# A change to a kernel

A Trainium2 kernel in raw Bass. Each change is traced through the code before it is run; then its result is given, and at the end why.

## The inputs

From the reference program:

~~~python
kernel_name = 'mk_cond_resid_d4_seqx_r4_10edf6'
~~~

The reference program's inputs, by name, type and shape:

~~~text
x: float32 [32, 64, 512]
itok_Bx257_0_4111: int32 [32, 257]
itok_B_37_3939: int32 [32]
itok_B_0_7: int32 [32]
itok_B_0_3: int32 [32]
itok_B_0_6: int32 [32]
L0_cond_Wq: float32 [512, 512]
L0_cond_Wk: float32 [256, 512]
L0_cond_Wv: float32 [256, 512]
L0_cond_Wo: float32 [512, 512]
L0_cond_q_norm_scale: float32 [64]
L0_cond_k_norm_scale: float32 [64]
L0_cond_k_blocks: float32 [4112, 4, 16, 64]
L0_cond_v_blocks: float32 [4112, 4, 16, 64]
L1_cond_weights: float32 [8, 64, 64]
L2_cond_W_base: float32 [512, 512]
L2_cond_Wt: float32 [512, 512]
L2_cond_A: float32 [4, 16, 512]
L2_cond_B_w: float32 [4, 512, 16]
L2_cond_Wp: float32 [512, 512]
L2_cond_scaling: float32 [4]
L3_cond_W: float32 [512, 512]
L3_cond_A: float32 [8, 16, 512]
L3_cond_Bm: float32 [8, 512, 16]
L3_cond_scalings: float32 [8]
~~~

## The kernel

This version passes the check below. Parts that the changes do not touch are left out, as marked.

~~~python
import concourse.bass as bass
from concourse import mybir
from contextlib import ExitStack
import numpy as np
NB, NT, D = 32, 64, 512
G, HD = 4, 64
BLOCK, WINDOW, NSLOT = 16, 256, 257
NPOOL = 16 * NSLOT
TILES = NB // 2
C = D // 128
WS = 21
NW = 5
WK = WS * BLOCK
CH = 3
KP = WK // CH
# ... lines 16 to 28 left out
NE2, NE3, RANK = 4, 8, 16
# ... lines 30 to 75 left out
class Tile:
    def __init__(self, j, c, size=4):
        self.j, self.c, self.size = j, c, size
    def n(self, per, plus):
        return self.j * (self.size * per) + (per * self.c + plus)
    def part(self, u):
        return 2 * self.c + u
    def b(self, u, per, plus):
        return self.j * (2 * self.size * per) + (per * self.part(u) + plus)
    def ring(self, u, pieces):
        q, r = divmod(self.part(u), RING)
        return r, self.j * (16 * pieces) + 16 * pieces * (q + 1)
# ... lines 88 to 90 left out
def build(nc, xt, xtok, kvrows, wkv, wq, wo, qs, ks, w1, wb, wt, a2t, b2t, wpt, s2, w3, a3t, b3t, s3,
# ... lines 92 to 95 left out
    with ctx:
        def sb(name, shape, dt=f32):
            return ctx.enter_context(nc.sbuf_tensor(name, shape, dt))
        def sem(name):
            return ctx.enter_context(nc.semaphore(name))
# ... lines 101 to 103 left out
        def con(name, rows=128):
            k, c, w = CONST[name]
            return cst[k][0:rows, c:c + w]
        ident = con("ident")
# ... lines 108 to 132 left out
        scl2, scl3 = sb("scl2", [128, 1]), sb("scl3", [128, 1])
# ... lines 134 to 154 left out
        xt_s = [sb("xt_s0", [128, C, 128])]
# ... lines 156 to 166 left out
        m23_s = [sb(f"m23_{w}", [128, C, 512], f32r) for w in ("hi", "lo")]
        wq_s = [sb(f"wq_{w}", [128, C, 512], f32r) for w in ("hi", "lo")]
        xq_s = [sb(f"xq_{w}", [128, C, 128], f32r) for w in ("hi", "lo")]
        wo_s = [sb(f"wo_{w}", [128, C, 512], f32r) for w in ("hi", "lo")]
        qt_s = sb("qt_s", [128, 512])
        early_ctx = ctx.enter_context(ExitStack())
        def early(name, shape, dt=f32):
            return early_ctx.enter_context(nc.sbuf_tensor(name, shape, dt))
# ... lines 175 to 182 left out
        def setup(name, shape, dt=f32):
            return setup_ctx.enter_context(nc.sbuf_tensor(name, shape, dt))
        ang = setup("ang", [128, TILES, 32])
        turns = setup("turns", [128, TILES, 32])
        rest = setup("rest", [128, TILES, 32])
# ... lines 188 to 193 left out
        wb_s = early("wb_s", [128, C, 512])
        w3_s = early("w3_s", [128, C, 512])
        b3_s = early("b3_s", [128, 512])
        a3_s = early("a3_s", [128, C, 128])
        down2_s = early("down2_s", [128, NE2, C, RANK])
        down3_s = early("down3_s", [128, NE3, C, RANK])
        up2t_s = early("up2t_s", [128, C, 2, 64])
        up2_s = early("up2_s", [128, 512])
        cross = early("cross", [128, 64])
        cross_s = early("cross_s", [128, NE3, 64])
        a2_s = early("a2_s", [128, C, 64])
        xk_s = [[early(f"xk_{w}{i}", [128, C, 128], f32r) for w in ("hi", "lo")] for i in range(2)]
        early_ctx.close()
        windows_more = sb("windows_more", [128, 4 * CH * 512])
        kv_s = [w[0:KP, CH * 512 * i:CH * 512 * (i + 1)].rearrange("p (c n) -> p c n", c=CH)
                for w in (windows, windows_more) for i in range(4)]
# ... lines 210 to 225 stand in the diff
        ob = [ctx.enter_context(nc.psum_tensor(f"ob{i}", [128, 512], f32)) for i in range(2)]
        names = """l_const l_few l_late l_index padded sel_mm l_table l_kvc l_kv l_scale l_wt l_wpt l_wb l_w3 l_ab3 l_w1 l_scl l_picks
            blank set_dve blk_ready tab_ready sin_done slot_ready scale_ready qtab_ready
            blkd_ready blkrow_mm blkrow_ev covered same_ready later_ready lose_mm wcode_ready win_mm rows_ready
            idx_mm idx_ready down2_mm down2_ev down3_mm down3_ev up2t_mm up2t_ev up2_mm up2_ev cross_mm cross_ev cross_ready
            wb_ident w3_ident w1_ident m23_mm m23_hi m23_lo b3_scaled up_mm up_ev up_stored tabs_stored split_hi split_lo
            wkv_hi wkv_lo xk_hi xk_lo ka_mm k_sq k_copied k_ms k_rstd k_t2 k_n k_rot
            wo_begun q_mm q_sq q_ss q_ms q_rstd q_n q_t2 q_rot qt_mm qt_ready l_xq xq_hi xq_lo
# ... lines 234 to 236 left out
        S = {n: sem(n) for n in names}
# ... lines 238 to 245 left out
        def wait_alone(eng, *waits):
            waits = [(sem, v if isinstance(v, int) else eng.snap(eng.to_reg(v)))
                     for sem, v in waits if not isinstance(v, int) or v > 0]
            if waits:
                eng.wait_ge(S["l_const"], 16)
# ... lines 251 to 257 stand in the diff
            tab, wave = ((costab, cosx), (costab, cosx), (sintab, nsinx), (sintab, sinx))[n]
            scale = nscale[w][:, 32 * (a ^ b):32 * (a ^ b) + 32].unsqueeze(1).to_broadcast([128, TILES, 32])
            return eng.tensor_tensor(tab[w][:, :, 32 * b:32 * b + 32], wave[:], scale, ALU.mult)
        @block.sync
        def _(sp):
            def load_xt(n, i):
                sp.dma_start(xt_s[i][:], xt[n]).then_inc(l_xt[i], 16)
# ... lines 265 to 279 left out
            late_pieces = [(w[:, c], src[:, c], name) for c in range(C) for w, src, name in ((wb_s, wb, "l_wb"), (w3_s, w3, "l_w3"))]
            late_pieces += [(a3_s[:], a3t, "l_ab3"), (b3_s[:], b3t, "l_ab3")]
            for n in range(TILES):
                if n < TILES - 4:
# ... lines 284 to 292 left out
                if n == TILES - 3:
                    sp.wait_ge(S["xk_lo"], TILES - 3 - SPLIT_A)
                    sp.dma_start(xt_s[0][:], xt[1]).then_inc(S["l_xq"], 16)
# ... lines 296 to 308 left out
            sp.dma_start(w1_tab.rearrange("s a b -> a s b"), w1_s[:]).then_inc(S["tabs_stored"], 16)
            sp.wait_ge(S["down2_ev"], 1)
            sp.dma_start(down2_tab.rearrange("e p c r -> p e c r"), down2_s[:]).then_inc(S["tabs_stored"], 16)
            sp.wait_ge(S["b3_scaled"], 1)
            sp.dma_start(up3_tab, b3_s[:]).then_inc(S["tabs_stored"], 16)
            def store_up_tables():
                for e in range(NE3 // 2):
                    sp.wait_ge(S["up_ev"], e + 1)
                    sp.dma_start(up2_tab[128 * e:128 * e + 128], up_s[e][:]).then_inc(S["up_stored"], 16)
                sp.wait_ge(S["up_stored"], 16 * NE3 // 2)
            def load_xq(n, before):
                after(sp, S["xq_lo"], before)
                sp.dma_start(xt_s[0][:], xt[n]).then_inc(S["l_xq"], 16)
            def load_picked(t, layer=True, up=True):
                i = t.c % 2
                for u in range(2):
                    n = t.n(2, u)
                    s, e2, e3 = (sp.value_load(picks_s[0:1, n + NB * k:n + NB * k + 1] if isinstance(n, int)
                                               else picks_s[0:1, bass.ds(n + NB * k, 1)], min_val=0, max_val=most)
                                 for k, most in enumerate((7, NE2 - 1, NE3 - 1)))
# ... lines 329 to 332 left out
                    if up:
                        for p in (32 * u, 64 + 32 * u):
                            sp.dma_start(up_sel[i][p:p + 16], up2_tab[bass.ds(e3 * 64 + e2 * 16, 16)]).then_inc(l_pick["up"][i], 16)
                            sp.dma_start(up_sel[i][p + 16:p + 32], up3_tab[bass.ds(e3 * 16, 16)]).then_inc(l_pick["up"][i], 16)
# ... lines 337 to 339 left out
            def tile(t, first, stores, more):
                if first:
                    sp.wait_ge(S["down3_ev"], 1)
                    sp.dma_start(down3_tab.rearrange("e p c r -> p e c r"), down3_s[:]).then_inc(S["tabs_stored"], 16)
                    sp.wait_ge(S["l_picks"], 16)
                    sp.wait_ge(S["tabs_stored"], 64)
                    load_picked(t, up=False)
# ... lines 347 to 352 stand in the diff
                    store_up_tables()
                if stores:
                    store_out(t.n(1, -2), t.n(1, -1))
                after(sp, S["out_mm"], t.n(1, -1))
                load_picked(t, layer=not first)
            tile(Tile(0, 0, 2), True, False, True)
            tile(Tile(0, 1, 2), False, False, True)
            tile(Tile(0, 2, 2), False, True, True)
            for j in range(TILES // 2 - 3):
                for c in (3, 4):
                    tile(Tile(j, c, 2), False, True, True)
            tile(Tile(0, TILES - 3, 2), False, True, True)
            tile(Tile(0, TILES - 2, 2), False, True, False)
            tile(Tile(0, TILES - 1, 2), False, True, False)
            store_out(TILES - 2, TILES - 1)
            store_out(TILES - 1, TILES)
            sp.wait_ge(S["stored"], 16 * (TILES + 1))
        @block.gpsimd
        def _(pool):
# ... lines 372 to 378 left out
            P = nc.gpsimd
            pool.wait_ge(S["slot_ready"], 1)
            P.indirect_dma_start(blk_i[:], None, table, bass.IndirectOffsetOnAxis(ap=first_slot[:], axis=0),
                                 bounds_check=NB * NSLOT - WS, oob_is_err=False).then_inc(S["l_table"], 16)
            pool.wait_ge(S["l_table"], 16)
            P.tensor_copy(blk[:, 0:WS], blk_i[:]).then_inc(S["blk_ready"], 1)
            pool.wait_ge(S["blk_ready"], 1)
            pool.wait_ge(S["padded"], 1)
# ... lines 387 to 398 stand in the diff
                src = idx_all[:, n:n + 1, :] if isinstance(n, int) else idx_all[:, bass.ds(n, 1), :]
                nc.gpsimd.tensor_copy(idx_b[i][:], src.rearrange("p a k -> p (a k)")).then_inc(S["idx_copied"], 1)
            kvpairs = kvrows.rearrange("(n a) f -> n (a f)", a=2)
            def gather_pair(t, u, k):
                r, done = t.ring(u + k, 2)
# ... lines 404 to 407 left out
            def gather_single(t, u, k):
                r, done = t.ring(u + k, 2)
                nc.gpsimd.indirect_dma_start(
                    kv_s[r][:, 2, :], None, kvrows, bass.IndirectOffsetOnAxis(ap=idx_b[r][:, CH:CH + 1], axis=0),
                    bounds_check=NPOOL * BLOCK - 1, oob_is_err=False).then_inc(kv_old[r], 16)
            def gather_new(t, u, k, chunks=range(CH)):
                r, done = t.ring(u + k, CH)
# ... lines 415 to 418 left out
            t0 = Tile(0, 0)
            for n in range(13):
                root("k", 4, n + 1)
                if n == 10:
                    pool.wait_ge(S["l_w1"], 16)
                    P.tensor_tensor(w1_s[:], w1_s[:], con("ident", 64)[:, 0:64].unsqueeze(1).to_broadcast([64, 8, 64]),
                                    ALU.add).then_inc(S["w1_ident"], 1)
            pool.wait_ge(S["idx_ready"], 1)
            for k in range(6):
                copy_index(t0, 0, k)
            root("k", 4, 14)
            pool.wait_ge(S["idx_copied"], 6)
            gather_pair(t0, 0, 0)
# ... lines 432 to 439 stand in the diff
                r, done = t.ring(u + k, 2)
                wait_alone(pool, (kv_old[r], done))
                gather_new(t, u, k, chunks)
            def slots(t, left):
# ... lines 444 to 467 left out
            for i in range(4):
                pool.wait_ge(kv_stored[i], 16 * TILES // 4)
            lay_over(t0, 0, 0)
            root("q", 8, 1)
            lay_over(t0, 0, 1)
            pool.wait_ge(S["up2t_mm"], 1)
            pool.wait_ge(S["split_lo"], STAGES)
            pool.wait_ge(S["qtab_ready"], 1)
            gather_pair(t0, 0, 2)
# ... lines 477 to 485 stand in the diff
            gather_single(t0, 0, 4)
            slots(t0, NB)
            for j in range(3):
                for c in range(1, 5):
                    slots(Tile(j, c), 8)
            for c in range(1, 3):
                slots(Tile(3, c), 8 - 2 * c)
        @block.scalar
        def _(act):
# ... lines 495 to 500 left out
            for d, s in ((scl2[0:64], s2), (scl2[64:128], s2), (scl3[:], s3)):
                act.dma_start(d, s).then_inc(S["l_scl"], 16)
            act.dma_start(picks_s[:], picks).then_inc(S["l_picks"], 16)
            def key_copy(n):
# ... lines 505 to 507 left out
                nc.scalar.activation(kvo[i][:], gb[n % 2][:], ACT.Copy).then_inc(S["k_copied"], 1)
            def xk_high(n):
                act.wait_ge(l_xt[n % 4], 16 * (n // 4) + 16)
                after(act, S["ka_mm"], n - 1 if n >= SPLIT_A + 2 else 0)
                nc.scalar.activation(xk_s[n % 2][0][:], xt_s[n % 4][:], ACT.Copy).then_inc(S["xk_hi"], 1)
# ... lines 513 to 524 left out
            def square(n, bank):
                act.wait_ge(S["q_mm"], n)
                nc.scalar.activation(nr["q"]["sq"][0][:], bank[:].rearrange("p (h d) -> p h d", h=8),
                                     ACT.Square).then_inc(S["q_sq"], 1)
            def queries(n, used, bank):
                act.wait_ge(S["qt_mm"], n)
                after(act, S["s_mm"], used)
                nc.scalar.activation(qt_s[:], bank[:], ACT.Copy).then_inc(S["qt_ready"], 1)
            HW = BLOCKS * NB // 2
            def evac(dst, src, ready, done):
                act.wait_ge(S[ready], 1)
                nc.scalar.activation(dst, src, ACT.Copy).then_inc(S[done], 1)
            brow = blkrow[:].rearrange("p s b -> p (s b)")
            def split_high(i):
                act.wait_ge(l_stage[i % STAGES], 16 * (i // STAGES + 1))
                nc.scalar.activation(splits[i][0], stage[i % STAGES][:], ACT.Copy).then_inc(S["split_hi"], 1)
            def xq_high(count, src, ready):
                act.wait_ge(S["l_xq"], 16 * count if isinstance(count, int) else ready)
                after(act, S["q_mm"], count - 1)
                nc.scalar.activation(xq_s[0][:], src[:], ACT.Copy).then_inc(S["xq_hi"], 1)
            def m23_high(c, bank):
                act.wait_ge(S["m23_mm"], c + 1)
                nc.scalar.activation(m23_s[0][:, c], bank[:], ACT.Copy).then_inc(S["m23_hi"], 1)
            key_square(0)
            key_square(1)
            for n in range(2, TILES):
                key_copy(n)
                if n >= SPLIT_A - 2 and n + 2 < TILES:
                    xk_high(n + 2)
                key_square(n)
                if n < 2 + C:
                    nc.scalar.activation(m23_s[0][:, n - 2], wkv_s[:, n - 2], ACT.Copy).then_inc(S["wkv_hi"], 1)
                if n == 4:
                    for i in range(2):
                        evac(brow[:, HW * i:HW * i + HW], ob[i][0:NB, 0:HW], "blkrow_mm", "blkrow_ev")
# ... lines 560 to 563 left out
                if n == 12:
                    evac(idx_all[:], tb[0][0:KP, 0:(2 + CH) * NB].rearrange("p (k b) -> p b k", b=NB), "idx_mm", "idx_ready")
            evac(down2_s[:].rearrange("p e c r -> p c e r"),
                 ob[0][:, 0:256].rearrange("p (c e r) -> p c e r", c=C, e=NE2), "down2_mm", "down2_ev")
            evac(up2t_s[:], ob[1][:, 0:256].rearrange("p (c r) -> p c r", c=C).unsqueeze(2).to_broadcast([128, C, 2, 64]),
# ... lines 569 to 582 stand in the diff
                    after(act, S["s_mm"], t.b(u, 4, 4 * (k - 1) + 2 * p + 2))
                    nc.scalar.activation(kt_s[p][:], tb[p][:, 0:WK], ACT.Copy).then_inc(S["kt_ev"], 1)
            def exps(t, u, k, g):
                i = (t.part(u) + k) % 2
                act.wait_ge(S["negs_ready"], t.b(u, 4, 4 * k + g + 1))
                after(act, S["pt_mm"], t.b(u, 4, 4 * (k - 2) + g + 1))
                nc.scalar.activation(prob[i][:, g, :], neg_s[:, g, :], ACT.Exp, bias=negmax[:, g:g + 1], scale=-1.0,
                                     accum_out=psum_p[i][:, g:g + 1]).then_inc(S["exp_done"], 1)
            def probs_t(t, u, g):
                act.wait_ge(S["pt_mm"], t.b(u, 4, g + 1))
                after(act, S["pv_mm"], t.b(u, 2, g // 2 - 1))
                nc.scalar.activation(pt_s[g][:], tb[g % 2][0:KP, 0:CH * 128].rearrange("p (c q) -> p c q", c=CH),
                                     ACT.Copy).then_inc(S["pt_ev"], 1)
            def attn_out(t, u):
                act.wait_ge(S["pv_mm"], t.b(u, 2, 2))
                after(act, S["wo_mm"], t.n(1, 0))
                nc.scalar.activation(ot_s[0][:, :, 64 * u:64 * u + 64],
                                     ob[u][:, 0:256].rearrange("p (k t) -> p k t", k=4), ACT.Copy).then_inc(S["ot_hi"], 1)
            def copy_bank(src, dst, ready, value, done):
                act.wait_ge(S[ready], value)
                nc.scalar.activation(dst, src, ACT.Copy).then_inc(S[done], 1)
            def layer1(t):
                act.wait_ge(S["l1_mm"], t.n(1, 0))
                for u in range(2):
                    last = nc.scalar.activation(x2t[:, :, 64 * u:64 * u + 64],
                                                (gb, ob)[u][1][:, 0:256].rearrange("p (c t) -> p c t", c=C), ACT.Copy)
# ... lines 609 to 611 left out
            def layer3(t):
                act.wait_ge(S["out_mm"], t.n(1, 0))
                act.wait_ge(S["stored"], t.n(16, 0))
                nc.scalar.activation(xo[:], gb[0][:], ACT.Copy).then_inc(S["xo_ready"], 1)
            def tile(t, first, last, more):
                if not first:
                    exps(t, 0, 0, 2)
# ... lines 619 to 638 stand in the diff
                exps(t, 0, 1, 2)
# ... lines 640 to 645 stand in the diff
                    xq_high(t.n(1, 3), xt_s[0], t.n(16, 48))
                probs_t(t, 1, 2)
                probs_t(t, 1, 3)
                if not first:
                    layer3(t)
                if not last:
                    exps(t, 1, 1, 0)
                    exps(t, 1, 1, 1)
                attn_out(t, 1)
                if not last:
                    keys(t, 1, 2)
# ... lines 657 to 669 stand in the diff
                for c in range(1, 5):
                    tile(Tile(j, c), False, False, True)
            tile(Tile(3, 1), False, False, True)
            tile(Tile(3, 2), False, False, False)
            tile(Tile(3, 3), False, True, False)
            end = Tile(4, 0)
# ... lines 676 to 679 left out
        def _(dve):
# ... lines 681 to 692 left out
            link(V.tensor_scalar(pos[:], pos[:], con("tpos"), None, ALU.add))
            inv = con("inv").unsqueeze(1).to_broadcast([128, TILES, 32])
            link(V.tensor_tensor(ang[:], pos[:].unsqueeze(2).to_broadcast([128, TILES, 32]), inv, ALU.mult))
            MAGIC = 1.5 * 2.0 ** 23
            link(V.tensor_scalar(turns[:], ang[:], float(1.0 / (2.0 * np.pi)), MAGIC, ALU.mult, ALU.add))
# ... lines 698 to 706 left out
            V.tensor_scalar(turns[:], turns[:], -1.0, float(np.pi / 2), ALU.mult, ALU.add).then_inc(S["tab_ready"], 1)
# ... lines 708 to 717 left out
            V.scalar_tensor_tensor(code[:], wt_tok[:], con("code", NB), cover[:], ALU.add, ALU.mult).then_inc(S["covered"], 1)
# ... lines 719 to 723 left out
            V.tensor_scalar(nscale["k"][:], nscale["k"][:], 1.0, None, ALU.add).then_inc(S["scale_ready"], 1)
# ... lines 725 to 729 left out
            def norm_rotate(w, h, src, dst, tab, value, sq, gate=None, before=None, midway=None, between=None):
                def done(step):
                    return S[w + "_" + step]
                k = nr[w]
                dve.wait_ge(done("sq"), value)
# ... lines 735 to 737 left out
                else:
                    V.reduce_sum(ss, k["sq"][sq][:], AX).then_inc(done("ss"), 1)
                    dve.wait_ge(done("ss"), value)
                V.tensor_scalar(k["ms"][:], ss, 1.0 / HD, 1e-6, ALU.mult, ALU.add).then_inc(done("ms"), 1)
# ... lines 742 to 749 left out
                V.tensor_tensor(k["t2"][:, :, 32:64], src[:, :, 0:32], sin[:, :, 32:64].to_broadcast([128, h, 32]),
                                ALU.mult).then_inc(done("t2"), 1)
                if midway:
                    midway()
                dve.wait_ge(done("t2"), value)
                V.tensor_tensor(k["t1"][:], k["t1"][:], k["t2"][:], ALU.add).then_inc(done("n"), 1)
# ... lines 756 to 759 left out
                dve.wait_ge(done("rstd"), value)
                dve.wait_ge(done("n"), value)
                V.tensor_tensor(dst, k["t1"][:], k["rstd"][:].unsqueeze(2).to_broadcast([128, h, 64]),
                                ALU.mult).then_inc(done("rot"), 1)
# ... lines 764 to 769 left out
            def xk_low(n):
                hi, lo = xk_s[n % 2]
                dve.wait_ge(S["xk_hi"], n - SPLIT_A + 1)
                V.tensor_tensor(lo[:], xt_s[n % 4][:], hi[:].bitcast(f32), ALU.subtract).then_inc(S["xk_lo"], 1)
            def split_low(i):
                hi, lo, _ = splits[i]
                dve.wait_ge(S["split_hi"], i + 1)
                V.tensor_tensor(lo, stage[i % STAGES][:], hi.bitcast(f32), ALU.subtract).then_inc(S["split_lo"], 1)
            def split_xq(count, src):
                dve.wait_ge(S["xq_hi"], count)
                V.tensor_tensor(xq_s[1][:], src[:], xq_s[0][:].bitcast(f32), ALU.subtract).then_inc(S["xq_lo"], 1)
            def query_tile(t, plus, before, midway, between, bank):
                norm_rotate("q", 8, bank[:].rearrange("p (h d) -> p h d", h=8), qrot[:].rearrange("p (h d) -> p h d", h=8),
                            t.n(1, plus), t.n(1, plus + 1), 0, before=before, midway=midway, between=between,
                            gate=lambda: after(dve, S["qt_mm"], t.n(1, plus)))
            def index_rows():
# ... lines 786 to 794 left out
                for k, parity in ((1, "even"), (2, "odd")):
                    V.tensor_scalar(pair_rows[:, :, k, :], fresh_rows[:, PAIR_Q[0]:PAIR_Q[-1] + 1, :], con(parity), None, ALU.mult)
                V.tensor_copy(single_rows[:, :, 1, :], fresh_rows[:, SINGLE_Q[0]:, :]).then_inc(S["rows_ready"], 1)
            def m23_low(c, bank):
                dve.wait_ge(S["m23_hi"], c + 1)
                V.tensor_tensor(m23_s[1][:, c], bank[:], m23_s[0][:, c].bitcast(f32), ALU.subtract).then_inc(S["m23_lo"], 1)
# ... lines 801 to 810 left out
            V.tensor_tensor(later[:], same[:, :, (WS - NW) * NB:WS * NB], con("order", NB).rearrange("p (j e) -> p j e", j=NW),
                            ALU.mult).then_inc(S["later_ready"], 1)
# ... lines 813 to 817 left out
            V.scalar_tensor_tensor(wcode[:, 0:NW * BLOCK], tb[0][0:NB, 0:NW * BLOCK], 0.0, code[:], ALU.is_equal, ALU.mult).then_inc(S["wcode_ready"], 1)
            wkv_low(3)
            key_tile(5)
            key_tile(6)
            xk_low(SPLIT_A)
            key_tile(7)
# ... lines 824 to 855 stand in the diff
                col = (lambda a: a[:, n:n + 1]) if isinstance(n, int) else (lambda a: a[:, bass.ds(n, 1)])
                V.scalar_tensor_tensor(m[:], con("diff"), col(band), con("diff"), ALU.subtract, ALU.mult).then_inc(S["mask_band"], 1)
                dve.wait_ge(S["mask_band"], t.b(u, 1, k + 1))
                V.tensor_scalar(m[:], m[:], col(limit), -NEG, ALU.is_gt, ALU.mult).then_inc(S["mask_ready"], 1)
            def scores(t, u, k, heads=range(G)):
                dve.wait_ge(S["mask_ready"], t.b(u, 1, k + 1))
                for g in heads:
                    wait_alone(dve, (S["s_mm"], t.b(u, 4, 4 * k + g + 1)),
                               (S["exp_done"], t.b(u, 4, 4 * (k - 1) + g + 1)))
                    V.tensor_tensor_reduce(out=neg_s[:, g, :], in0=sbk[g % 2][:, 0:WK], in1=mask[(t.part(u) + k) % 2][:],
                                           scale=-1.0 / 16, scalar=3.0e38, op0=ALU.add, op1=ALU.min,
                                           accum_out=negmax[:, g:g + 1]).then_inc(S["negs_ready"], 1)
# ... lines 868 to 871 left out
            def norm(t, u, k, heads):
                i = (t.part(u) + k) % 2
                dve.wait_ge(S["rinv_ready"], t.b(u, 2, 2 * k + heads[0] // 2 + 1))
                for g in heads:
                    V.tensor_scalar(prob[i][:, g, :], prob[i][:, g, :], rinv[i][:, g:g + 1], None, ALU.mult).then_inc(S["prob_ready"], 1)
            def attn_residual(t):
                dve.wait_ge(S["wo_mm"], t.n(1, 0))
                dve.wait_ge(S["l_xtok"], t.n(16, 0))
                V.tensor_tensor(x1[:], gb[1][:], xtok_s[:], ALU.add).then_inc(S["x1_ready"], 1)
# ... lines 881 to 883 left out
            def split_attn(t, u):
                dve.wait_ge(S["ot_hi"], t.b(u, 1, 1))
                V.tensor_tensor(ot_s[1][:, :, 64 * u:64 * u + 64], ob[u][:, 0:256].rearrange("p (k t) -> p k t", k=4),
                                ot_s[0][:, :, 64 * u:64 * u + 64].bitcast(f32), ALU.subtract).then_inc(S["ot_lo"], 1)
            def own_ranks(t):
                dve.wait_ge(S["z_mm"], t.n(1, 0))
                V.tensor_tensor(zm[:], ob[1][:, 0:128], con("same_u"), ALU.mult).then_inc(S["z_ready"], 1)
# ... lines 891 to 899 stand in the diff
                    attn_residual(t)
                    make_mask(t, 1, 0)
                if not last:
                    make_mask(t, 1, 1)
                def before():
                    scores(t, 0, 1, (0, 1))
                def midway():
                    inverse(t, 0, 1, 0)
                    norm(t, 0, 1, (0, 1))
# ... lines 909 to 924 stand in the diff
                inverse(t, 0, 1, 1)
                norm(t, 0, 1, (2, 3))
                split_attn(t, 0)
                if more:
                    split_xq(t.n(1, 3), xt_s[0])
                if not last:
                    scores(t, 1, 1, (0, 1))
                    scores(t, 1, 1, (2, 3))
                split_attn(t, 1)
                if not last:
                    inverse(t, 1, 1, 0)
# ... lines 936 to 946 stand in the diff
            for j in range(3):
                for c in range(1, 5):
                    tile(Tile(j, c), False, False, True)
            tile(Tile(3, 1), False, False, True)
            tile(Tile(3, 2), False, False, False)
            tile(Tile(3, 3), False, True, False)
            end = Tile(4, 0)
# ... lines 954 to 957 left out
        def _(pe):
            mm = nc.tensor.matmul
            def dense(bank, lhs, rhs, more=None):
                for c in range(C):
                    last = mm(bank, lhs(c), rhs(c), start=(c == 0), stop=(c == C - 1 and more is None))
                return last
            def dense3(bank, lhs, rhs, low, begun=None):
                for c in range(C):
                    for b in range(2):
                        last = mm(bank, lhs(0, c), rhs(b, c), start=(c == 0 and b == 0), stop=False)
# ... lines 968 to 970 left out
                for c in range(C):
                    last = mm(bank, lhs(1, c), rhs(0, c), start=False, stop=(c == C - 1))
# ... lines 973 to 985 left out
            def key_tile(n):
# ... lines 987 to 992 left out
                else:
                    hi, lo = xk_s[n % 2]
# ... lines 995 to 1003 left out
            def queries(count, bank):
                pe.wait_ge(S["xq_hi"], count)
                dense3(bank[:], lambda p, c: xq_s[p][:, c, :], lambda p, c: wq_s[p][:, c, :],
                       (S["xq_lo"], count)).then_inc(S["q_mm"], 1)
            def queries_t(n, bank):
                pe.wait_ge(S["q_rot"], n)
                o = bank[:].rearrange("p (a v q t) -> p a q v t", a=2, v=2, q=2)
                for k in range(4):
                    last = nc.tensor.transpose(o[:, k // 2, k % 2], qrot[:, 128 * k:128 * k + 128], ident)
                last.then_inc(S["qt_mm"], 1)
# ... lines 1014 to 1032 left out
            for g in range(SPREAD):
                last = mm(tb[1][32 * g:32 * g + 32, 0:DEPTH * NB].rearrange("p (q b) -> p q b", b=NB), con("ones", NB), spread[:, g],
# ... lines 1035 to 1040 left out
            for j in range(NW):
                for k in range(NW):
                    last = mm(tb[0][0:NB, BLOCK * j:BLOCK * j + BLOCK], later[:, k, NB * j:NB * j + NB],
# ... lines 1044 to 1048 left out
            for j in range(NW):
                for g in range(SPREAD):
                    last = mm(ob[0][32 * g:32 * g + 32, 0:DEPTH * NB].rearrange("p (q b) -> p q b", b=NB),
# ... lines 1052 to 1057 left out
            for n in range(12, TILES):
                key_tile(n)
            def narrow(bank, width, lhs, rhs, ks=range(C)):
                for k in ks:
# ... lines 1062 to 1074 stand in the diff
            narrow(ob[1], 64, lambda c, k: wpt_s[:, c, 128 * k:128 * k + 128], lambda c: b2_s[:, c, :]).then_inc(S["up2t_mm"], 1)
# ... lines 1076 to 1100 stand in the diff
                pe.wait_ge(kv_new[r], done)
                for p in range(2):
                    after(pe, S["pt_ev"], t.b(u, 4, 4 * (k - 2) + 3 + p))
                    for c in range(CH):
                        last = nc.tensor.transpose(tb[p][:, KP * c:KP * c + KP], kv_s[r][:, c, 128 * p:128 * p + 128],
                                                   ident[0:KP, 0:KP])
                    last.then_inc(S["kt_mm"], 1)
            def scores(t, u, k, heads):
                if (t.part(u) + k) % 2 == 0 and heads[0] == 0:
                    pe.wait_ge(S["qt_ready"], t.n(1, (u + k) // 2 + 1))
                for g in heads:
                    p, h = g // 2, g % 2
                    if h == 0:
                        pe.wait_ge(S["kt_ev"], t.b(u, 2, 2 * k + p + 1))
                    after(pe, S["negs_ready"], t.b(u, 4, 4 * k + g - 1))
                    v = (u + k) % 2
                    half_rows = slice(64 * h, 64 * h + 64)
                    mm(sbk[h][:, 0:WK], qt_s[half_rows, 256 * p + 128 * v:256 * p + 128 * v + 128], kt_s[p][half_rows, :],
                       start=True, stop=True).then_inc(S["s_mm"], 1)
            def probs_t(t, u, g, last_batch):
# ... lines 1121 to 1123 left out
                elif last_batch:
# ... lines 1125 to 1141 left out
            def project(t, more=True):
                pe.wait_ge(S["qt_ready"], t.n(1, 1) if more else TILES)
# ... lines 1144 to 1159 left out
            def ranks(t):
                pe.wait_ge(S["x2_ready"], t.n(1, 0))
                picked(t, "down", 64)
                for c in range(C // 2):
                    for h in range(2):
                        k = C // 2 * h + c
                        last = mm(ob[1][64 * h:64 * h + 64, 0:128], down_sel[(t.c + 1) % 2][:, k], x2t[:, k, :],
                                  start=(c == 0), stop=(c == C // 2 - 1))
                last.then_inc(S["z_mm"], 1)
            def layer3(t, queries_in_bank):
                if queries_in_bank:
                    pe.wait_ge(S["q_t2"], t.n(1, 2))
                pe.wait_ge(S["x2_hi"], t.n(1, 0))
                for c in range(C):
                    for b in range(2):
                        mm(gb[0][:], x2s[0][:, c, :], m23_s[b][:, c, :], start=(c == 0 and b == 0), stop=False)
            def layer3_low(t):
                pe.wait_ge(S["x2_lo"], t.n(1, 0))
                for c in range(C):
                    mm(gb[0][:], x2s[1][:, c, :], m23_s[0][:, c, :], start=False, stop=False)
            def layer3_ranks(t):
                pe.wait_ge(S["z_ready"], t.n(1, 0))
                picked(t, "up", 128)
                mm(gb[0][:], zm[:], up_sel[(t.c + 1) % 2][:], start=False, stop=True).then_inc(S["out_mm"], 1)
            def tile(t, first, last):
                if not first:
                    project(t)
                probs_t(t, 0, 0, False)
# ... lines 1188 to 1211 stand in the diff
                if not last:
# ... lines 1213 to 1224 stand in the diff
                probs_t(t, 1, 3, last)
# ... lines 1226 to 1232 stand in the diff
                    scores(t, 1, 1, (2, 3))
                    keys_t(t, 1, 2)
            t0 = Tile(0, 0)
            pe.wait_ge(S["m23_lo"], 2)
# ... lines 1237 to 1252 stand in the diff
            for j in range(3):
                for c in range(1, 5):
                    tile(Tile(j, c), False, False)
            tile(Tile(3, 1), False, False)
            tile(Tile(3, 2), False, False)
            tile(Tile(3, 3), False, True)
            end = Tile(4, 0)
# ... lines 1260 to 1265 left out
def kernel(x, itok_Bx257_0_4111, itok_B_37_3939, itok_B_0_7, itok_B_0_3, itok_B_0_6,
# ... lines 1267 to 1275 left out
    xf = x.reshape(TILES, 128, D)
    wq = np.asarray(L0_cond_Wq).T.reshape(D, 2, 2, 2, HD)
    wo = np.asarray(L0_cond_Wo).T.reshape(2, 2, 2, HD, D)
    rows = np.concatenate([np.asarray(a).transpose(0, 2, 1, 3).reshape(NPOOL * BLOCK, G * HD)
# ... lines 1280 to 1312 left out
~~~

## The check

Each version is built for the chip and then run in the instruction-level simulator with its race detector on. The run must end, and the outputs must be finite and agree with the reference within bounds. A version can fail by a data race, a semaphore race, a deadlock, NaN or inf, wrong values, a read of memory that it has not written, or a refusal by the build. The simulator fills memory that was never written with NaN and refuses most reads of bytes that still belong to an earlier tile.

## Change 1, to the kernel above

~~~diff
--- before.py
+++ after.py
@@ -210,16 +210,18 @@
         up_s = [sb(f"up_s{i}", [128, 512]) for i in range(NE3 // 2)]
         kt_s = [sb(f"kt_s{p}", [128, WK]) for p in range(2)]
         mask = [sb(f"mask{i}", [128, WK]) for i in range(2)]
-        xtok_s = sb("xtok_s", [128, 512])
         down_sel = [sb(f"down_sel{i}", [128, C, 64]) for i in range(2)]
-        pt_s = [sb(f"pt_s{i}", [KP, CH, 128]) for i in range(G)]
-        up_sel = [sb(f"up_sel{i}", [128, 512]) for i in range(2)]
-        ot_s = [sb(f"ot_{w}", [128, 4, 128], f32r) for w in ("hi", "lo")]
         x1 = sb("x1", [128, 512])
         x2t = sb("x2t", [128, C, 128])
         x2s = [sb(f"x2_{w}", [128, C, 128], f32r) for w in ("hi", "lo")]
         zm = sb("zm", [128, 128])
         xo = sb("xo", [128, 512])
+        up_sel = [sb(f"up_sel{i}", [128, 512]) for i in range(2)]
+        xtok_s = sb("xtok_s", [128, 512])
+        sb("rest_of_w3", [128, 64])
+        ot_s = [sb(f"ot_{w}", [128, 4, 128], f32r) for w in ("hi", "lo")]
+        sb("tables_below", [128, (NE2 + NE3) * C * RANK + C * 128 + 512 + 64 + NE3 * 64 + C * 64])
+        pt_s = [sb(f"pt_s{i}", [KP, CH, 128]) for i in range(G)]
         gb = [ctx.enter_context(nc.psum_tensor(f"gb{i}", [128, 512], f32)) for i in range(2)]
         sbk = [ctx.enter_context(nc.psum_tensor(f"sbk{i}", [128, 512], f32)) for i in range(2)]
         tb = [ctx.enter_context(nc.psum_tensor(f"tb{i}", [128, 512], f32)) for i in range(2)]
@@ -251,7 +253,7 @@
                 for sem, v in waits:
                     eng.wait_ge(sem, v)
         splits = [(w[0][:, c], w[1][:, c], src[:, c]) for w, src in ((wq_s, wq), (wo_s, wo)) for c in range(C)]
-        LATE_A = TILES // 2 + 2
+        LATE_A = TILES // 2
         SPLIT_A = 10
         def angle_table(eng, w, n):
             a, b = n // 2, n % 2
@@ -347,6 +349,8 @@
                 wait_alone(sp, (S["s_mm"], t.b(1, 4, 2)))
                 if more:
                     load_xq(t.n(1, 2), t.n(1, 2))
+                if first:
+                    sp.wait_ge(S["m23_mm"], C)
                 after(sp, S["x1_ready"], t.n(1, 0))
                 sp.dma_start(xtok_s[:], xtok[t.n(1, 0)]).then_inc(S["l_xtok"], 16)
                 if first:
@@ -387,12 +391,6 @@
             pool.wait_ge(S["l_late"], 16)
             P.tensor_tensor(blkd[:], blk[:].unsqueeze(2).to_broadcast([NB, BLOCKS, NB]),
                             con("ident", NB)[:, 0:NB].unsqueeze(1).to_broadcast([NB, BLOCKS, NB]), ALU.mult).then_inc(S["blkd_ready"], 1)
-            def add_identity(w, loaded, done):
-                pool.wait_ge(S[loaded[0]], loaded[1])
-                for c in range(C):
-                    d = w[:, c, 128 * c:128 * c + 128]
-                    last = P.tensor_tensor(d, d, ident, ALU.add)
-                last.then_inc(S[done], 1)
             def copy_index(t, u, k):
                 i = (t.part(u) + k) % RING
                 n = t.b(u, 1, k)
@@ -432,8 +430,9 @@
             root("k", 4, 15)
             gather_single(t0, 0, 0)
             root("k", 4, 16)
-            add_identity(wb_s, ("l_wb", 16 * C), "wb_ident")
-            add_identity(w3_s, ("l_w3", 16 * C), "w3_ident")
+            pool.wait_ge(S["l_scl"], 48)
+            pool.wait_ge(S["l_ab3"], 32)
+            P.tensor_scalar(b3_s[:], b3_s[:], scl3[:], 1.0, ALU.mult, ALU.mult).then_inc(S["b3_scaled"], 1)
             gather_pair(t0, 0, 1)
             gather_single(t0, 0, 1)
             def lay_over(t, u, k, chunks=range(CH)):
@@ -477,9 +476,6 @@
             gather_single(t0, 0, 2)
             gather_pair(t0, 0, 3)
             gather_single(t0, 0, 3)
-            pool.wait_ge(S["l_scl"], 48)
-            pool.wait_ge(S["l_ab3"], 32)
-            P.tensor_scalar(b3_s[:], b3_s[:], scl3[:], 1.0, ALU.mult, ALU.mult).then_inc(S["b3_scaled"], 1)
             lay_over(t0, 0, 2)
             pool.wait_ge(S["cross_mm"], 1)
             gather_pair(t0, 0, 4)
@@ -569,14 +565,11 @@
                  "up2t_mm", "up2t_ev")
             m23_high(0, tb[0])
             split_high(5)
-            square(1, sbk[0])
+            m23_high(1, tb[1])
             split_high(6)
             split_high(7)
-            m23_high(1, tb[1])
-            queries(1, 0, sbk[1])
-            m23_high(2, ob[0])
+            square(1, sbk[0])
             xq_high(2, xt_s[0], 32)
-            m23_high(3, ob[1])
             def keys(t, u, k, parts=range(2)):
                 for p in parts:
                     act.wait_ge(S["kt_mm"], t.b(u, 2, 2 * k + p + 1))
@@ -619,20 +612,20 @@
                     exps(t, 0, 0, 3)
                 probs_t(t, 0, 0)
                 probs_t(t, 0, 1)
-                if first:
-                    act.wait_ge(S["up2_mm"], 1)
-                    act.wait_ge(S["l_scl"], 48)
-                    nc.scalar.activation(up2_s[:], gb[1][:], ACT.Copy, scale=scl2[:]).then_inc(S["up2_ev"], 1)
                 if not last:
                     square(t.n(1, 2), gb[0])
                 probs_t(t, 0, 2)
                 probs_t(t, 0, 3)
-                if not first:
+                if first:
+                    m23_high(2, gb[1])
+                else:
                     layer1(t)
                 exps(t, 0, 1, 0)
                 exps(t, 0, 1, 1)
                 if not first:
                     layer1_high(t)
+                if first:
+                    act.wait_ge(S["tabs_stored"], 64)
                 attn_out(t, 0)
                 if not last:
                     keys(t, 1, 1)
@@ -640,6 +633,8 @@
                 exps(t, 0, 1, 3)
                 probs_t(t, 1, 0)
                 probs_t(t, 1, 1)
+                if first:
+                    m23_high(3, ob[1])
                 if not last:
                     queries(t.n(1, 2), t.b(1, 4, 4), gb[1])
                 if more:
@@ -657,13 +652,15 @@
             act.sem_inc(S["stored"], 16)
             act.wait_ge(S["split_lo"], len(splits))
             keys(Tile(0, 0), 0, 0)
-            exps(Tile(0, 0), 0, 0, 0)
-            exps(Tile(0, 0), 0, 0, 1)
             evac(down3_s[:].rearrange("p e c r -> p c e r"),
                  gb[0][:].rearrange("p (c e r) -> p c e r", c=C, e=NE3), "down3_mm", "down3_ev")
-            exps(Tile(0, 0), 0, 0, 2)
-            exps(Tile(0, 0), 0, 0, 3)
             evac(cross[:], ob[1][:, 0:64], "cross_mm", "cross_ev")
+            queries(1, 0, sbk[1])
+            act.wait_ge(S["up2_mm"], 1)
+            act.wait_ge(S["l_scl"], 48)
+            nc.scalar.activation(up2_s[:], gb[1][:], ACT.Copy, scale=scl2[:]).then_inc(S["up2_ev"], 1)
+            for g in range(G):
+                exps(Tile(0, 0), 0, 0, g)
             keys(Tile(0, 0), 0, 1)
             tile(Tile(0, 0), True, False, True)
             for j in range(3):
@@ -824,32 +821,39 @@
             xk_low(SPLIT_A + 1)
             index_rows()
             key_tile(8)
+            def add_identity(w, loaded, done):
+                dve.wait_ge(S[loaded], 16 * C)
+                for c in range(C):
+                    d = w[:, c, 128 * c:128 * c + 128]
+                    last = V.tensor_tensor(d, d, ident, ALU.add)
+                last.then_inc(S[done], 1)
             for n in range(SPLIT_A - 1, TILES):
                 if n + 3 < TILES:
                     xk_low(n + 3)
                 key_tile(n)
+                if n == 13:
+                    add_identity(wb_s, "l_wb", "wb_ident")
+                elif n == 14:
+                    add_identity(w3_s, "l_w3", "w3_ident")
             split_xq(1, xq_first)
             for i in range(C):
                 split_low(i)
             for n in range(4):
                 last = angle_table(V, "q", n)
             last.then_inc(S["qtab_ready"], 1)
+            m23_low(0, tb[0])
             split_low(4)
-            m23_low(0, tb[0])
-            dve.wait_ge(S["qtab_ready"], 1)
-            query_tile(Tile(0, 0), 0, None, None, None, sbk[0])
             split_low(5)
             m23_low(1, tb[1])
             split_low(6)
             split_low(7)
+            dve.wait_ge(S["qtab_ready"], 1)
+            query_tile(Tile(0, 0), 0, None, None, None, sbk[0])
             link(V.tensor_scalar(start[:], k0f[:], -16.0, con("wpos"), ALU.mult, ALU.add))
             link(V.scalar_tensor_tensor(start[:], r0f[:], 1.0, start[:], ALU.add, ALU.max))
             V.scalar_tensor_tensor(band[:], r0f[:], float(WINDOW), start[:], ALU.add, ALU.add)
             link(V.tensor_scalar(start[:], start[:], -1.0, 0.25, ALU.mult, ALU.add))
             link(V.scalar_tensor_tensor(limit[:], r0f[:], WINDOW + 0.25, start[:], ALU.add, ALU.mult))
-            split_xq(2, xt_s[0])
-            m23_low(2, ob[0])
-            m23_low(3, ob[1])
             def make_mask(t, u, k):
                 m = mask[(t.part(u) + k) % 2]
                 n = t.b(u, 1, k)
@@ -891,9 +895,8 @@
             def tile(t, first, last, more):
                 norm(t, 0, 0, (0, 1))
                 if first:
-                    dve.wait_ge(S["cross_ev"], 1)
-                    V.tensor_tensor(cross_s[:], cross[:].unsqueeze(1).to_broadcast([128, NE3, 64]),
-                                    con("hot3").unsqueeze(2).to_broadcast([128, NE3, 64]), ALU.mult).then_inc(S["cross_ready"], 1)
+                    for e in range(NE3 // 2):
+                        carry(e)
                 inverse(t, 0, 0, 1)
                 norm(t, 0, 0, (2, 3))
                 if not first:
@@ -909,16 +912,14 @@
                     scores(t, 0, 1, (2, 3))
                 def between():
                     if first:
-                        carry(0)
-                        carry(1)
+                        m23_low(2, gb[1])
                 if last:
                     before()
                     midway()
                 else:
                     query_tile(t, 1, before, midway, between, gb[0])
                 if first:
-                    carry(2)
-                    carry(3)
+                    m23_low(3, ob[1])
                 else:
                     split_x2(t)
                     own_ranks(t)
@@ -936,11 +937,15 @@
             def carry(e):
                 dve.wait_ge(S["up2_ev"], 1)
                 dve.wait_ge(S["up_mm"], e + 1)
-                V.scalar_tensor_tensor(up_s[e][:], (gb[1], ob[1], gb[0], ob[1])[e][:], scl2[:], up2_s[:],
+                V.scalar_tensor_tensor(up_s[e][:], (ob[0], gb[0], ob[1], gb[1])[e][:], scl2[:], up2_s[:],
                                        ALU.mult, ALU.add).then_inc(S["up_ev"], 1)
             t0 = Tile(0, 0)
             make_mask(t0, 0, 0)
             make_mask(t0, 0, 1)
+            split_xq(2, xt_s[0])
+            dve.wait_ge(S["cross_ev"], 1)
+            V.tensor_tensor(cross_s[:], cross[:].unsqueeze(1).to_broadcast([128, NE3, 64]),
+                            con("hot3").unsqueeze(2).to_broadcast([128, NE3, 64]), ALU.mult).then_inc(S["cross_ready"], 1)
             scores(t0, 0, 0)
             inverse(t0, 0, 0, 0)
             tile(t0, True, False, True)
@@ -1062,13 +1067,8 @@
                     for c in range(C):
                         last = mm(bank[:, width * k:width * k + width], lhs(c, k), rhs(c), start=(c == 0), stop=(c == C - 1))
                 return last
-            def fold(k):
-                if k == 2:
-                    pe.wait_ge(S["down2_ev"], 1)
-                elif k == 3:
-                    pe.wait_ge(S["up2t_ev"], 1)
-                dense((tb[0], tb[1], ob[0], ob[1])[k][:], lambda c: wb_s[:, c, 128 * k:128 * k + 128],
-                      lambda c: w3_s[:, c, :]).then_inc(S["m23_mm"], 1)
+            def fold(k, bank):
+                dense(bank[:], lambda c: wb_s[:, c, 128 * k:128 * k + 128], lambda c: w3_s[:, c, :]).then_inc(S["m23_mm"], 1)
             pe.wait_ge(S["l_wt"], 16 * (C + 1))
             narrow(ob[0], 64, lambda c, k: wt_s[:, c, 128 * k:128 * k + 128], lambda c: a2_s[:, c, :]).then_inc(S["down2_mm"], 1)
             pe.wait_ge(S["l_wpt"], 16 * (C + 1))
@@ -1076,25 +1076,15 @@
             pe.wait_ge(S["wb_ident"], 1)
             pe.wait_ge(S["w3_ident"], 1)
             pe.wait_ge(S["idx_ready"], 1)
-            fold(0)
+            fold(0, tb[0])
+            fold(1, tb[1])
             pe.wait_ge(S["split_lo"], C)
             queries(1, sbk[0])
-            fold(1)
-            queries_t(1, sbk[1])
-            fold(2)
-            fold(3)
             def carried(e):
                 pe.wait_ge(S["cross_ready"], 1)
                 pe.wait_ge(S["b3_scaled"], 1)
-                if e == 0:
-                    pe.wait_ge(S["up2_ev"], 1)
-                elif e == 1:
-                    pe.wait_ge(S["cross_ev"], 1)
-                elif e == 2:
-                    pe.wait_ge(S["q_t2"], 2)
-                else:
-                    pe.wait_ge(S["up_ev"], 2)
-                mm((gb[1], ob[1], gb[0], ob[1])[e][:], cross_s[:, 2 * e:2 * e + 2, :].rearrange("p a r -> p (a r)"), b3_s[:],
+                pe.wait_ge(S[("down2_ev", "down3_ev", "cross_ev", "up2_ev")[e]], 1)
+                mm((ob[0], gb[0], ob[1], gb[1])[e][:], cross_s[:, 2 * e:2 * e + 2, :].rearrange("p a r -> p (a r)"), b3_s[:],
                    start=True, stop=True).then_inc(S["up_mm"], 1)
             def keys_t(t, u, k):
                 r, done = t.ring(u + k, CH)
@@ -1188,24 +1178,26 @@
                 probs_t(t, 0, 1, False)
                 if not last:
                     if first:
-                        pe.wait_ge(S["down3_ev"], 1)
+                        pe.wait_ge(S["up_ev"], 2)
                     queries(t.n(1, 2), gb[0])
                 probs_t(t, 0, 2, False)
                 probs_t(t, 0, 3, False)
-                if not first:
+                if first:
+                    pe.wait_ge(S["up_ev"], NE3 // 2)
+                    fold(2, gb[1])
+                else:
                     layer1(t)
                 scores(t, 0, 1, (0, 1))
                 values(t, 0, 0)
                 values(t, 0, 1)
-                if first:
-                    carried(0)
-                    carried(1)
-                else:
+                if not first:
                     ranks(t)
                 scores(t, 0, 1, (2, 3))
                 if not last:
                     keys_t(t, 1, 1)
-                if not first:
+                if first:
+                    fold(3, ob[1])
+                else:
                     layer3(t, not last)
                 probs_t(t, 1, 0, last)
                 probs_t(t, 1, 1, last)
@@ -1213,12 +1205,9 @@
                     if not first:
                         pe.wait_ge(S["x2_ready"], t.n(1, 0))
                     else:
-                        pe.wait_ge(S["up_ev"], 1)
+                        pe.wait_ge(S["m23_lo"], 3)
                     queries_t(t.n(1, 2), gb[1])
-                if first:
-                    carried(2)
-                    carried(3)
-                else:
+                if not first:
                     layer3_low(t)
                     layer3_ranks(t)
                 probs_t(t, 1, 2, last)
@@ -1226,7 +1215,7 @@
                 if not last:
                     scores(t, 1, 1, (0, 1))
                 if first:
-                    pe.wait_ge(S["up_ev"], NE3 // 2)
+                    pe.wait_ge(S["m23_lo"], C)
                 values(t, 1, 0)
                 values(t, 1, 1)
                 if not last:
@@ -1237,16 +1226,17 @@
             keys_t(t0, 0, 0)
             pe.wait_ge(S["k_copied"], TILES - 1)
             pe.wait_ge(S["l_ab3"], 32)
-            narrow(gb[0], 128, lambda c, k: wb_s[:, c, 128 * k:128 * k + 128], lambda c: a3_s[:, c, :], range(2))
-            scores(t0, 0, 0, (0, 1))
-            narrow(gb[0], 128, lambda c, k: wb_s[:, c, 128 * k:128 * k + 128], lambda c: a3_s[:, c, :],
-                   range(2, C)).then_inc(S["down3_mm"], 1)
-            scores(t0, 0, 0, (2, 3))
+            narrow(gb[0], 128, lambda c, k: wb_s[:, c, 128 * k:128 * k + 128], lambda c: a3_s[:, c, :]).then_inc(S["down3_mm"], 1)
+            pe.wait_ge(S["up2t_ev"], 1)
+            dense(ob[1][:, 0:64], lambda c: a3_s[:, c, :], lambda c: up2t_s[:, c, 0, :]).then_inc(S["cross_mm"], 1)
+            queries_t(1, sbk[1])
             pe.wait_ge(S["k_copied"], TILES)
             dense(gb[1][:], lambda c: up2t_s[:, c, :, :].rearrange("p a r -> p (a r)"),
                   lambda c: w3_s[:, c, :]).then_inc(S["up2_mm"], 1)
-            pe.wait_ge(S["m23_lo"], C)
-            dense(ob[1][:, 0:64], lambda c: a3_s[:, c, :], lambda c: up2t_s[:, c, 0, :]).then_inc(S["cross_mm"], 1)
+            for g in (0, 2):
+                scores(t0, 0, 0, (g, g + 1))
+            for e in range(NE3 // 2):
+                carried(e)
             pe.wait_ge(S["split_lo"], len(splits))
             keys_t(t0, 0, 1)
             tile(t0, True, False)
~~~

### Trace

1. The diff, hunk by hunk.
 - SBUF order: `xtok_s`, `up_sel`, `ot_s`, `pt_s` move behind `xo`; pads `rest_of_w3` and `tables_below` are added. The early region (`wb_s`, `w3_s`, `b3_s`, ...) is overlaid by these later tensors.
 - `LATE_A` goes from 18 to 16.
 - SP: `if first: sp.wait_ge(S["m23_mm"], C)` before the `xtok_s` load.
 - Pool: `add_identity` leaves; `b3_scaled` moves earlier.
 - ACT: `m23_high(2)`, `m23_high(3)` move into the first tile, on `gb[1]` and `ob[1]`; `queries(1)` moves behind `cross_ev`, and `up2_ev` moves before the first tile; a `tabs_stored` 64 wait is added before `attn_out`.
 - DVE: `add_identity` arrives at n == 13 and 14; `m23_low`, `carry`, `cross_s` move.
 - PE: `fold(k, bank)`, `carried`, `narrow`, `cross_mm`, `queries_t` move.

2. Layout. Does a later tensor land on `w3_s` or `wb_s` while `fold(3)` still reads them in the first tile? Early order, in words: `wb_s` 2048, `w3_s` 2048, `b3_s` 512, `a3_s` 512, `down2_s` 256, `down3_s` 512, `up2t_s` 512, `up2_s` 512, `cross` 64, `cross_s` 512, `a2_s` 256, `xk_s` 2048. The pad is (4+8)*4*16 + 512 + 512 + 64 + 512 + 256 = 2624, covering `down2_s`, `down3_s`, `up2_s`, `cross`, `cross_s`, `a2_s`; `b3_s` or `up2t_s` supplies one further 512. The overlay starts with `windows_more` at 4*3*512 = 6144 words, and lines 175 to 182, left out, place other early tensors first, so exact offsets cannot be formed. The pad names say that `xtok_s` falls on the end part of `w3_s`, `rest_of_w3` fills it, `ot_s` (1024) falls on `b3_s` and `a3_s`, and `pt_s` (4*384 = 1536) falls on `xk_s`. Check: 1024 + 2624 = 3648 words, and from `b3_s` to the end of `a2_s` the sum is 512+512+256+512+512+512+64+512+256 = 3648. The sum agrees exactly, so `pt_s` begins at `xk_s`, and `xtok_s` + 64 ends at `w3_s`'s end.

3. Working backward from `w3_s`'s end: 64, `xtok_s` 512, `up_sel` 1024 give 1600, leaving 448 words of `w3_s` under the tail of `xo`; `x1`, `x2t`, `x2s`, `zm` lie across `wb_s`. All are written from the second tile (`if not first`). Is `up_sel` filled while `fold` reads? In the first SP tile `load_picked(t, up=False)` skips `up`; the later `load_picked(t, layer=not first)` comes after the `m23_mm` C wait, as does `xtok_s`. Those loads write `w3_s` bytes after all folds. `up2_mm` also reads `w3_s`, but precedes the folds on PE, whose matmuls complete in program order. This closes.

4. `down_sel` (512) and `mask`, `kt_s` come before `x1`. Backward: `xo` 512, `zm` 128, `x2s` 1024, `x2t` 512, `x1` 512, `down_sel` 512 total 3200; from the end of `w3_s`, 1600 + 3200 = 4800 exceeds 4096 by 704. So `down_sel` (4288 to 4800) lies below `wb_s` entirely, and `x1` (3776 to 4288) straddles its start by 192. `down_sel` written early by `load_picked(t, up=False)` therefore misses `wb_s`. `mask`, at 336 words each, lies lower still. What lies under it is in the left-out lines, and these tensors keep their order and places since only tensors after `mask` moved, apart from `down_sel` sliding down by 512.

5. `ot_s` over `b3_s` and `a3_s`. First write is `attn_out(t, 0)` in the first tile. Readers of `b3_s`: Pool's `tensor_scalar`, which raises `b3_scaled`, then the `carried(e)` matmuls and the SP store `up3_tab`. Readers of `a3_s`: `narrow` and `cross_mm`, both before on PE. ACT waits `tabs_stored` 64, which is four DMAs of 16: w1, down2, up3, down3; all four are exactly the total, so full landing is implied. `attn_out` waits `pv_mm` 2, which follows the `carried` matmuls on PE. The second word of `ot_s`, the low half, is 512 words over `a3_s`; its DVE write follows `ot_hi`. Ordered.

6. Does that `tabs_stored` wait deadlock? SP's down3 store waits `down3_ev`, issued on ACT before the tile. SP's up3 store waits `b3_scaled`, from Pool after `l_scl` and `l_ab3`. `l_ab3` loads come from SP's late pieces, issued in the loop before. Pool reaches that point after `root("k", 4, 16)`, in the pre-tile phase. SP then issues both stores before any wait on the first tile's attention. No cycle is visible here.

7. `pt_s` over `xk_s`: first write is `probs_t(t, 0, 0)` in ACT after `pt_mm`. The readers of `xk_s` are key tiles on PE, long before `pt_mm`, and DVE's `xk_low`; its read of the high half and its write (`xk_lo`) precede the key tile's last matmuls through a wait. Closed by PE order.

8. PSUM `gb[1]` and `ob[1]` in the first tile. PE issues `carried` 0..3 on `ob[0], gb[0], ob[1], gb[1]`, with waits `down2_ev, down3_ev, cross_ev, up2_ev`. Each frees the bank: `down2` in `ob[0]`, `down3` in `gb[0]`, `cross` in `ob[1]`, `up2` in `gb[1]`. `ob[1]` earlier held `up2t`, and `cross_mm` waits `up2t_ev`. `gb[0]`/`gb[1]` held key tiles, guarded by `k_copied` TILES-1 and TILES.

9. `carry(e)` on DVE lies at the first tile, after `norm(t,0,0,(0,1))`. PE `queries(gb[0])` waits `up_ev` 2, covering `carry(1)` on `gb[0]`. `fold(2, gb[1])` waits `up_ev` 4. `values` to `ob[0]` comes later. `fold(3, ob[1])` is after it too. `norm` needs `rinv_ready`, from DVE's `inverse` after exps of part 0, and those precede `probs_t`; DVE reaches `carry` after `inverse(t0,0,0,0)`, which needs exps 0 and 1. ACT issues `up2_ev` before exps. PE issues `carried` before the tile, after `scores`. Scores 2 and 3 wait `negs_ready`, and DVE `scores` needs `s_mm`. `cross_ready` is placed before DVE `scores`. No cycle.

10. ACT `m23_high(2, gb[1])` waits `m23_mm` 3, DVE `m23_low(2)` in `between` reads `gb[1]` after `m23_hi` 3. PE `queries_t(gb[1])` waits `m23_lo` 3. But ACT order: `square(2, gb[0])`, `probs_t` 2, 3, `m23_high(2)`, `exps(0,1,0)`. PE: `probs_t` 2, 3 then `fold(2)`, then scores for k=1. DVE `before` does scores 0,1 in `query_tile`; `midway` requires exps 0,1; then `between`. `m23_hi` 3 precedes those exps. Progress holds.

11. `m23_high(3, ob[1])`: ACT after `probs_t(1,0)`, `probs_t(1,1)`. PE: `fold(3)`, then `probs_t(1,0/1)`, which need `norm(t,0,1)` from DVE. `norm` (0,1) is in `midway`. PE `queries_t` needs `m23_lo` 3 and `q_rot` 2, both from DVE `query_tile`, before its `m23_low(3)`. PE `probs_t(1,2)` and (1,3) need `norm(2,3)`, after DVE `m23_low(3)`, which needs `m23_hi` 4 from ACT after `probs_t(1,1)`: those depend only on DVE `midway`. ACT `queries` then waits `qt_mm` 2. Chain closes. `values(t,1,*)` to `ob[1]` waits `m23_lo` C = 4.

12. `xt_s[0]`: `split_xq(2, xt_s[0])` moves after masks; SP `load_xq(2,2)` waits `xq_lo` 2. ACT `xq_high(2)` follows `square(1)` and waits `q_mm` 1, while PE runs `queries(1)` before `cross_mm`. DVE `query_tile` before it needs `q_sq` from ACT and `q_rstd` from Pool; the `qt_mm` gate is at count 0. `queries_t` to `sbk[1]` waits `q_rot` 1, and ACT `queries(1)` frees it by `qt_ready`, which PE scores await. `up2_ev` and `cross_ev` come in PE order: cross, queries_t, up2; ACT evacuates in that order.

13. `add_identity` on DVE waits `l_wb` and `l_w3` at 16*C = 64; at n = 13, key tiles ahead continue. `LATE_A` = 16 starts the SP late loads two tiles earlier; SP's issue of them depends on lines 284 to 292, left out. The late loads by n = 13 in DVE need SP at roughly n of 16 plus; SP's loop waits such as `xk_lo` at TILES - 3 - SPLIT_A = 19. DVE at n = 13 has done `xk_lo` to index 16, that is 7 increments. If SP's loop body at n near 20 waits on a key tile past 13 before the eighth late piece, a cycle arises. With SP starting at 16 and prefetching 4 tiles into slots, n = 16 loads tile 20 or so after tile 16's use. `TILES` is 16 here, since NB // 2 = 16.

14. Correcting step 13: TILES = 16, so LATE_A goes from 10 to 8, and `TILES - 3 - SPLIT_A` is 3. SP at n loads tile n + 4 after tile n is consumed. Late pieces start at n = 8; with pieces in pairs, 8 pieces for wb and w3 interleaved need several iterations, n = 8..15 at one per trip, or 8..11 at two. SP at n = 13 waits `xk_lo` 3 (tile 12), and DVE does `xk_low(12)` at n = 9. So the visible wait at SP's loop end needs an `xk_lo` count, which DVE emits three key tiles ahead: `xk_low(15)` comes at n = 12, before the wait at n == 13. The visible SP waits therefore precede the DVE block. The overlaid home of `wb_s`, shared with setup or stage buffers, is guarded in the left-out lines.

15. Weighing: the identity reads `cst` and `wb_s` in SBUF, legal on VectorE, all starting at partition 0. The same-engine overlaps inside add_identity touch disjoint columns. The riskiest new access is the `ot_s` write over `b3_s`/`a3_s`, closed by `tabs_stored` 64 and PE order; the next is the earlier late loads by `LATE_A`, whose guards are in part unprinted. No failure was followed to its end; the forecast is a pass, with residual doubt about the late-load targets.

Verdict before the run: it passes the check (chance of passing: 69 in 100).

### Result

The version passed the check.

## Why change 1 passed

A near version failed with a data race:

~~~text
RaceCondition: Single-core race (core 0)
WRITE(ot_hi) without proper synchronization with prior op READ(b3_s) that updates tabs_stored to 48, but this WRITE only waited on tabs_stored >= 0. The prior op is SDMA packets on HWDGE queue of SP (qSPDynamicHW) engines 0,1,2,3,4,5,6,7,8,9,10,11,12,13,14,15 (#71 on engine 0).
Prior Instruction I-161 :  SP DMACopy wait:S[b3_scaled]>=1 out=[dt.float32@up3_tab_set:[[512, 128], [1, 512]]] in=[dt.float32@b3_s_set:[[512, 128], [1, 512]]] queue=qSPDynamicHW mode=Copy oob_is_err=True cce_op=AluOpType.bypass single_packet=False ant_dge_precooked=True  update:S[tabs_stored]+=16
[cut]
~~~

From that version to this one:

~~~diff
--- before.py
+++ after.py
@@ -625,4 +625,6 @@
                 if not first:
                     layer1_high(t)
+                if first:
+                    act.wait_ge(S["tabs_stored"], 64)
                 attn_out(t, 0)
                 if not last:
~~~

The change moves `ot_s` behind `rest_of_w3`, so the closed early region's bytes under it now include `b3_s`. In the first tile ACT's `attn_out(t, 0)` writes `ot_s[0]`, while SP's `sp.dma_start(up3_tab, b3_s[:])` reads `b3_s`. Waiting for the matmuls that read `b3_s` says nothing about that DMA: `b3_scaled` starts both, and nothing on the way to `pv_mm` waits for the store.

The line that orders them is `act.wait_ge(S["tabs_stored"], 64)`, under `if first:` before `attn_out(t, 0)`. Four stores raise `tabs_stored` by 16 each (w1, down2, up3, down3), so 64 is the whole total and implies that all have landed. The DMA page of the Trainium skill supports this: only the full increment means that a DMA's data has landed.

The near version differs by exactly that wait. Its message names the pair: `WRITE(ot_hi)` against `READ(b3_s)`, the store that brings `tabs_stored` to 48, with the write having waited only on `tabs_stored >= 0`. The wait for 64 covers 48. The rule, that an engine's write over reused bytes must be ordered after the earlier DMA read, comes from the message. Whether a chip would show the overlap in time is not run.

The trace in hindsight. The forecast was right. Step 5 decided it: it paired `attn_out` with the `up3_tab` store and closed it by `tabs_stored` 64, the line the near version lacks.

Step 13 took `LATE_A` as 16 and `TILES - 3 - SPLIT_A` as 19, where the code gives 8 and 3; its "index 16, that is 7 increments" is index 15 and 6, since `xk_low(n + 3)` stops at tile 15. Step 14 put `TILES` at 16 and `LATE_A` at 8, which the code confirms (18 and 16 in step 1 are likewise wrong: 10 to 8).

Step 2 says "`b3_s` or `up2t_s` supplies one further 512": it is `up2t_s`, which with the six tensors that it lists makes the pad's 2624, and `b3_s` and `a3_s` together make up the other 1024 of 3648; its totals, 2624 and 3648, recount correctly.

Step 3 says that `up2_mm` "precedes the folds on PE", but `fold(0, tb[0])` and `fold(1, tb[1])` come before it; it precedes `fold(2, gb[1])` and `fold(3, ob[1])`, which is enough for the wait on `m23_mm` at `C`.

Steps 2 to 4, 13 and 14 rest partly on left-out lines; the pass settles the simulator's view of those overlays and late loads.

To carry over. When tensors are re-laid over a closed region, list the DMA stores that still read the old tensors, and check that the first writer of the new one is ordered after their full semaphore total, beyond the compute readers.
